# A change to a kernel

A Trainium2 kernel in Tile for eight cores. Each change is traced through the code before it is run; then its result is given, and at the end why.

## The inputs

From the reference program:

~~~python
kernel_name = 'mk_macaron_d1_jaxref_r8_fa618f'
_drawn_inputs = setup_float32
def setup_float32(seed: int=0):
    np.random.seed(seed)
    _w = jnp.asarray
    def _L0_attn_setup():
        import jax, jax.numpy as jnp
        import numpy as np
        EMBED_DIM = 128
        NUM_HEADS = 16
        HEAD_DIM = EMBED_DIM // NUM_HEADS
        KERNEL_SIZE = 64
        B, L = (2, 256)
        key = jax.random.key(0)
        ks = jax.random.split(key, 6)
        x = jax.random.normal(ks[0], (B, L, EMBED_DIM), dtype=jnp.float32)
        qkv_w = jax.random.normal(ks[1], (EMBED_DIM, 3 * EMBED_DIM), dtype=jnp.float32) / np.sqrt(EMBED_DIM)
        qkv_b = jnp.zeros((3 * EMBED_DIM,), dtype=jnp.float32)
        out_w = jax.random.normal(ks[2], (EMBED_DIM, EMBED_DIM), dtype=jnp.float32) / np.sqrt(EMBED_DIM)
        out_b = jnp.zeros((EMBED_DIM,), dtype=jnp.float32)
        proj = jax.random.normal(ks[3], (NUM_HEADS, HEAD_DIM, KERNEL_SIZE), dtype=jnp.float32) / np.sqrt(HEAD_DIM)
        return {'x': x, 'qkv_w': qkv_w, 'qkv_b': qkv_b, 'out_w': out_w, 'out_b': out_b, 'proj': proj}
    _L0_attn_in = _L0_attn_setup()
    def _L0_ffn_setup():
        import jax, jax.numpy as jnp
        import numpy as np
        B, S, D, F, E = (8, 128, 128, 512, 8)
        EPS = 1e-05
        key = jax.random.key(0)
        ks = jax.random.split(key, 4)
        s = 0.02
        return {'input_features': jax.random.normal(ks[0], (B, S, D), jnp.float32), 'centroids': jax.random.normal(ks[1], (E, D), jnp.float32) * 0.1, 'ln_g': jnp.ones((E, D), jnp.float32), 'ln_b': jnp.zeros((E, D), jnp.float32), 'w1': jax.random.normal(ks[2], (E, D, F), jnp.float32) * s, 'b1': jnp.zeros((E, F), jnp.float32), 'w2': jax.random.normal(ks[3], (E, F, D), jnp.float32) * s, 'b2': jnp.zeros((E, D), jnp.float32)}
    _L0_ffn_in = _L0_ffn_setup()
    _d = {'L0_attn_x': _L0_attn_in['x'], 'L0_attn_qkv_w': _L0_attn_in['qkv_w'], 'L0_attn_qkv_b': _L0_attn_in['qkv_b'], 'L0_attn_out_w': _L0_attn_in['out_w'], 'L0_attn_out_b': _L0_attn_in['out_b'], 'L0_attn_proj': _L0_attn_in['proj'], 'L0_ffn_centroids': _L0_ffn_in['centroids'], 'L0_ffn_ln_g': _L0_ffn_in['ln_g'], 'L0_ffn_ln_b': _L0_ffn_in['ln_b'], 'L0_ffn_w1': _L0_ffn_in['w1'], 'L0_ffn_b1': _L0_ffn_in['b1'], 'L0_ffn_w2': _L0_ffn_in['w2'], 'L0_ffn_b2': _L0_ffn_in['b2']}
    _x0 = _d['L0_attn_x']
    _d['L0_attn_x'] = jax.random.normal(jax.random.fold_in(jax.random.key(0), 1), (2, 1024, 128), dtype=_x0.dtype)
    del _x0
    return _d
def setup_float32(seed=0):
    import zlib
    import numpy as np
    out = dict(_drawn_inputs(seed))
    spreads = {'L0_attn_qkv_b': (0.0, 0.1),
     'L0_attn_out_b': (0.0, 0.1),
     'L0_ffn_ln_g': (1.0, 0.6),
     'L0_ffn_ln_b': (0.0, 2.0),
     'L0_ffn_b1': (0.0, 0.558),
     'L0_ffn_b2': (0.0, 0.1)}
    factors = {}
    for name, (base, spread) in spreads.items():
        noise = np.random.default_rng([zlib.crc32(name.encode()), seed]).standard_normal(out[name].shape)
        drawn = base * np.exp(spread * noise) if base else spread * noise
        out[name] = jnp.asarray(drawn.astype(out[name].dtype))
    for name, factor in factors.items():
        out[name] = (out[name] * factor).astype(out[name].dtype)
    return out
def setup_inputs():
    return {k: jnp.asarray(v).astype(jnp.bfloat16) for k, v in setup_float32(0).items()}
~~~

## The kernel

This version passes the check below. Lines that stand in the diff are not repeated here, as marked.

~~~python
from concourse import mybir
import concourse.bass as bass
BF = mybir.dt.bfloat16
# ... lines 4 to 9 stand in the diff
    return {"L0_attn_x": (("core_a"), ("core_b", "hbm"), None)}
def kernel(tc, ins, outs):
    nc = tc.nc
    v, act, pe, pool, sp = nc.vector, nc.scalar, nc.tensor, nc.gpsimd, nc.sync
    out = outs[0]
    X = ins["L0_attn_x"]
    with (
        tc.sbuf_pool(name="c", bufs=1) as cp,
        tc.sbuf_pool(name="w", bufs=1) as wp,
        tc.sbuf_pool(name="h", bufs=4) as hp,
        tc.sbuf_pool(name="s", bufs=2) as wk,
# ... lines 21 to 35 stand in the diff
        w2 = wp.tile([128, 8, 4, 128], BF, name="w2")
        qkvw = wp.tile([128, 384], BF, name="qkvw")
        def ldw(lo, hi):
# ... lines 39 to 46 stand in the diff
        act.preload_act_table_set("natural_log_exp_and_others")
        wz = cp.tile([128, 128], BF, name="wz")
        v.memset(wz[:], 0.0)
        ident = cp.tile([128, 128], BF, name="ident")
# ... lines 51 to 153 stand in the diff
                        pe.matmul(ps[:], h[:, c, t * 128:(t + 1) * 128], w2[:, e, c, :], start=(c == 0), stop=(c == 3))
                    if e == 7:
# ... lines 156 to 259 stand in the diff
            b = (j // 4) * 4
            if j > b:
                pool.memset(tbl[:, j, b:j], 1.0)
        wsel = cp.tile([128, 8], F32, name="wsel")
# ... lines 264 to 276 stand in the diff
        pool.tensor_tensor(cb[:], smT[:, 8:16], smT[:, 0:8], A.subtract)
        pool.tensor_scalar(cb[:], cb[:], 1.0 / 128, None, A.mult)
# ... lines 279 to 286 stand in the diff
        rr = wk.tile([128, 2], F32, name="arr")
        nb = wk.tile([128, 2], F32, name="anb")
        zb = wk.tile([128, 2, 128], BF, name="azb")
        for t in range(2):
            v.bn_stats(st[:, t, :], x2[:, t, :])
            v.bn_aggr(mv[:, t, :], st[:, t, :])
# ... lines 293 to 300 stand in the diff
            pe.transpose(pz[:, t, :], zb[:, t, :], ident[:])
        act.copy(zT[:].rearrange("p k t -> p t k"), pz[:])
# ... lines 303 to 324 stand in the diff
        for t in range(2):
            for p in range(8):
                rhs = va[:, t, 2 * p:2 * p + 2, :].rearrange("p h d -> p (h d)")
                pe.matmul(psS[:, 18 * p:18 * p + 18], kf[:, t, 128 * p:128 * p + 128], rhs,
                          start=False, stop=(t == 1), skip_group_check=True)
        for p in range(8):
            rhs = va[:, 0, 2 * p:2 * p + 2, :].rearrange("p h d -> p (h d)")
            pe.matmul(ps0[:, 18 * p:18 * p + 18], kf[:, 0, 128 * p:128 * p + 128], rhs, start=True, stop=True)
        send = wp.tile([128, 144], BF, name="send")
        every = wp.tile([128, 8, 144], BF, name="every")
        bm = bmask[:].rearrange("p a b c -> p (a b c)")
        v.tensor_tensor(send[:], psS[:], bm, A.mult)
        s0 = wp.tile([128, 144], BF, name="s0")
        with tc.collective(replica_groups=[list(range(8))], shared_outs=[every[:]], sems=1) as cc:
            (rsem,) = cc.sems
# ... lines 340 to 396 stand in the diff
            pj = pa.tile([128, 128], F32, name="pj", tag="acc")
# ... lines 398 to 414 stand in the diff
            inc = cc.remote_dma_broadcast_einops(alls[:].rearrange("p r t f -> p r (t f)"), x4[:].rearrange("p t f -> p (t f)"),
                                                 remote_sem=rsem, repeat="R p f -> S p R f")
            cc.wait_inc(rsem, inc, acquire=[alls[:]])
        o = out[:, :, :].flatten().rearrange("(r p f) -> p r f", r=8, p=128)
        af = alls[:].rearrange("p r t f -> p r (t f)")
        sp.dma_start(out=o[:, 0:4], in_=af[:, 0:4])
        act.dma_start(out=o[:, 4:8], in_=af[:, 4:8])
~~~

## The check

Each version is built for the chip and then run in the instruction-level simulator with its race detector on. The run must end, and the outputs must be finite and agree with the reference within bounds. A version can fail by a data race, a semaphore race, a deadlock, NaN or inf, wrong values, a read of memory that it has not written, or a refusal by the build. The simulator fills memory that was never written with NaN and refuses most reads of bytes that still belong to an earlier tile. Tile gives a tile its slot at its first write; tiles of one tag take their slots in the order in which the code first writes them, while other ready work may be reordered; a deadlock over slots is found when the kernel is built.

## Change 1, to the kernel above

~~~diff
--- before.py
+++ after.py
@@ -4,6 +4,7 @@
 F32 = mybir.dt.float32
 A = mybir.AluOpType
 AF = mybir.ActivationFunctionType
+ET = mybir.EngineType
 EPS = 1e-5
 BIG = 3.0e38
 def input_shard_spec():
@@ -21,15 +22,20 @@
         tc.psum_pool(name="big", bufs=4) as pb,
         tc.psum_pool(name="acc", bufs=2) as pa,
         tc.psum_pool(name="tp", bufs=2) as pt,
+        tc.manual_schedule(engines={ET.PE, ET.DVE, ET.Activation}),
     ):
         def big():
             return pb.tile([128, 512], F32, name="big", tag="big")
+        def warm(n, rhs, lhs=None):
+            ps = big()
+            for _ in range(n):
+                pe.matmul(ps[:, 0:128], wz[:], rhs, start=True, stop=True)
         x0 = wp.tile([128, 2, 128], BF, name="x0")
         sp.dma_start(out=x0[:].rearrange("p t f -> p (t f)"), in_=X[:, :, :].flatten().rearrange("(p f) -> p f", p=128))
         sm = wp.tile([24, 128], BF, name="sm")
         act.dma_start(out=sm[0:8, :], in_=ins["L0_ffn_ln_g"][:, :])
+        act.dma_start(out=sm[16:24, :], in_=ins["L0_ffn_centroids"][:, :])
         sp.dma_start(out=sm[8:16, :], in_=ins["L0_ffn_ln_b"][:, :])
-        act.dma_start(out=sm[16:24, :], in_=ins["L0_ffn_centroids"][:, :])
         b1r = wp.tile([8, 512], BF, name="b1r")
         sp.dma_start(out=b1r[:], in_=ins["L0_ffn_b1"][:, :])
         w1 = wp.tile([128, 8, 512], BF, name="w1")
@@ -39,8 +45,8 @@
             sp.dma_start(out=w1[:, lo:hi, :], in_=ins["L0_ffn_w1"][lo:hi, :, :].rearrange("e d f -> d e f"))
             sp.dma_start(out=w2[:, lo:hi, :, :], in_=ins["L0_ffn_w2"][lo:hi, :, :].rearrange("e (p c) d -> p e c d", c=4))
         ldw(0, 1)
+        ldw(1, 2)
         sp.dma_start(out=qkvw[:], in_=ins["L0_attn_qkv_w"][:, :])
-        ldw(1, 2)
         ldw(2, 4)
         ldw(4, 6)
         ldw(6, 8)
@@ -51,103 +57,133 @@
         v.memset(ident[:], 0.0)
         pool.affine_select(out=ident[:], in_=ident[:], compare_op=A.not_equal, fill=1.0, base=0,
                            pattern=[[-1, 128]], channel_multiplier=1)
+        one1 = cp.tile([128, 1], F32, name="one1")
+        v.memset(one1[:], 1.0)
+        hm = cp.tile([128, 4, 4], BF, name="hm")
+        v.memset(hm[:], 1.0)
         inv128 = cp.tile([1, 128], BF, name="inv128")
         v.memset(inv128[:], 1.0 / 128)
         ones = cp.tile([1, 128], BF, name="ones")
         v.memset(ones[:], 1.0)
-        zrow = cp.tile([1, 288], BF, name="zrow")
+        zrow = cp.tile([1, 144], BF, name="zrow")
         v.memset(zrow[:], 0.0)
-        one1 = cp.tile([128, 1], F32, name="one1")
-        v.memset(one1[:], 1.0)
-        cen = cp.tile([128, 128], BF, name="cen")
-        v.tensor_scalar(cen[:], ident[:], 1.0, -1.0 / 128, A.mult, A.add)
-        hm = cp.tile([128, 16], BF, name="hm")
-        v.memset(hm[:], 1.0)
-        pool.affine_select(out=hm[:], in_=hm[:], compare_op=A.is_ge, fill=0.0, base=0,
-                           pattern=[[-8, 16]], channel_multiplier=1)
-        pool.affine_select(out=hm[:], in_=hm[:], compare_op=A.is_ge, fill=0.0, base=7,
-                           pattern=[[8, 16]], channel_multiplier=-1)
         proj = wp.tile([128, 64], BF, name="proj")
         pool.dma_start(out=proj[:], in_=ins["L0_attn_proj"][:, :, :].rearrange("h d m -> (h d) m"))
         qkvb = wp.tile([128, 2], BF, name="qkvb")
         pool.dma_start(out=qkvb[:], in_=ins["L0_attn_qkv_b"][0:256].rearrange("(t p) -> p t", p=128))
         b2 = wp.tile([8, 128], BF, name="b2")
         pool.dma_start(out=b2[:], in_=ins["L0_ffn_b2"][:, :])
-        def warm(n, rhs):
-            pw0 = pb.tile([128, 512], F32, name="big", tag="big")
-            for _ in range(n):
-                pe.matmul(pw0[:, 0:128], wz[:], rhs, start=True, stop=True)
-        warm(38, wz[:])
+        pool.affine_select(out=hm[:], in_=hm[:], compare_op=A.is_ge, fill=0.0, base=0,
+                           pattern=[[-32, 4], [-8, 4]], channel_multiplier=1)
+        pool.affine_select(out=hm[:], in_=hm[:], compare_op=A.is_ge, fill=0.0, base=7,
+                           pattern=[[32, 4], [8, 4]], channel_multiplier=-1)
         smT = wp.tile([128, 24], F32, name="smT")
         smC = wp.tile([128, 8], BF, name="smC")
         Ch = wp.tile([128, 8], BF, name="Ch")
         Cl = wp.tile([128, 8], BF, name="Cl")
         b1f = wp.tile([128, 4, 8], F32, name="b1f")
         W1s = wp.tile([128, 8, 4, 128], BF, name="W1s")
-        def ffn(x, xo, folded):
-            st = wk.tile([128, 2, 6], F32, name="st")
-            mv = wk.tile([128, 2, 2], F32, name="mv")
-            vv = wk.tile([128, 2, 2], F32, name="vv")
-            rr = wk.tile([128, 2, 2], F32, name="rr")
-            nb = wk.tile([128, 2], F32, name="nb")
-            zb = wk.tile([128, 2, 128], BF, name="zb")
-            for t in range(2):
-                v.bn_stats(st[:, t, :], x[:, t, :])
-                v.bn_aggr(mv[:, t, :], st[:, t, :])
-            v.tensor_scalar(vv[:, 0, :], mv[:, :, 1], 1.0 + EPS, EPS * EPS, A.mult, A.add)
-            v.tensor_scalar(vv[:, 1, :], mv[:, :, 1], EPS, None, A.add)
-            vf, rf = vv[:].rearrange("p a b -> p (a b)"), rr[:].rearrange("p a b -> p (a b)")
-            act.activation(rf, vf, AF.Ln)
-            act.activation(rf, rf, AF.Exp, scale=-0.5)
-            pz = pt.tile([128, 2, 128], BF, name="pz", tag="tp")
-            for t in range(2):
-                if folded:
-                    v.scalar_tensor_tensor(nb[:, t:t + 1], mv[:, t, 0:1], rr[:, 0, t:t + 1], one1[:], A.mult, A.subtract)
-                    v.tensor_scalar(zb[:, t, :], x[:, t, :], rr[:, 0, t:t + 1], nb[:, t:t + 1], A.mult, A.subtract)
-                else:
-                    v.tensor_scalar(zb[:, t, :], x[:, t, :], mv[:, t, 0:1], rr[:, 0, t:t + 1], A.subtract, A.mult)
-                pe.transpose(pz[:, t, :], zb[:, t, :], ident[:])
-            zT = wk.tile([128, 256], BF, name="zT")
-            pzf = pz[:].rearrange("p t k -> p (t k)")
-            if folded:
-                act.copy(zT[:], pzf)
-                xe = [zT] * 8
-            else:
-                xe = [wk.tile([128, 256], BF, name=f"xe{e}", tag=f"xe{e}") for e in range(8)]
-                act.activation(xe[0][:], pzf, AF.Identity, scale=smT[:, 0:1], bias=smT[:, 8:9])
-                v.tensor_copy(zT[:], pzf)
-                v.tensor_scalar(xe[1][:], zT[:], smT[:, 1:2], smT[:, 9:10], A.mult, A.add)
-                for e in range(2, 8):
-                    pool.tensor_scalar(xe[e][:], zT[:], smT[:, e:e + 1], smT[:, 8 + e:9 + e], A.mult, A.add)
-            paff = pt.tile([128, 2, 8], F32, name="paff", tag="tp")
-            for t in range(2):
-                pe.matmul(paff[:, t, :], zT[:, 128 * t:128 * t + 128], Ch[:], start=True, stop=False)
-                pe.matmul(paff[:, t, :], zT[:, 128 * t:128 * t + 128], Cl[:], start=False, stop=True)
-            mx = wk.tile([128, 2, 8], F32, name="mx")
-            sc = wk.tile([128, 2, 8], F32, name="sc")
-            scb = wk.tile([128, 2, 8], BF, name="scb")
-            al = wk.tile([128, 2], F32, name="al")
-            ha = wk.tile([128, 2], F32, name="ha")
-            nr = wk.tile([128, 2], F32, name="nr")
-            hr = wk.tile([128, 2], F32, name="hr")
-            hb = wk.tile([128, 2], F32, name="hb")
-            base = wk.tile([128, 2, 128], F32, name="base")
-            v.scalar_tensor_tensor(nr[:], vv[:, 0, :], -1.0, rr[:, 0, :], A.mult, A.mult)
-            v.tensor_tensor(nr[:], nr[:], rr[:, 1, :], A.mult)
-            v.tensor_scalar(hr[:], rr[:, 1, :], 0.5, 1.0, A.mult, A.add)
-            v.scalar_tensor_tensor(hb[:], mv[:, :, 0], 0.5, rr[:, 1, :], A.mult, A.mult)
-            for t in range(2):
-                v.max(mx[:, t, :], paff[:, t, :])
-            for t in range(2):
-                act.activation(al[:, t:t + 1], mx[:, t, 0:1], AF.Exp, scale=nr[:, t:t + 1])
-            v.tensor_scalar(ha[:], al[:], 2.0, 2.0, A.mult, A.add)
-            v.reciprocal(ha[:], ha[:])
-            for t in range(2):
-                v.tensor_scalar(sc[:, t, :], paff[:, t, :], mx[:, t, 0:1], ha[:, t:t + 1], A.is_equal, A.mult)
-            for t in range(2):
-                v.tensor_scalar(base[:, t, :], x[:, t, :], hr[:, t:t + 1], hb[:, t:t + 1], A.mult, A.subtract)
-            cur = [base[:, t, :] for t in range(2)]
-            def down(e, h):
+        cen = cp.tile([128, 128], BF, name="cen")
+        class Ffn:
+            def stats(s, x):
+                s.x = x
+                s.st = wk.tile([128, 2, 6], F32, name="st")
+                s.mv = wk.tile([128, 2, 2], F32, name="mv")
+                s.vv = wk.tile([128, 2, 2], F32, name="vv")
+                s.rr = wk.tile([128, 2, 2], F32, name="rr")
+                for t in range(2):
+                    v.bn_stats(s.st[:, t, :], x[:, t, :])
+                for t in range(2):
+                    v.bn_aggr(s.mv[:, t, :], s.st[:, t, :])
+                v.tensor_scalar(s.vv[:, 0, :], s.mv[:, :, 1], 1.0 + EPS, EPS * EPS, A.mult, A.add)
+                v.tensor_scalar(s.vv[:, 1, :], s.mv[:, :, 1], EPS, None, A.add)
+                vf, rf = s.vv[:].rearrange("p a b -> p (a b)"), s.rr[:].rearrange("p a b -> p (a b)")
+                act.activation(rf, vf, AF.Ln)
+                act.activation(rf, rf, AF.Exp, scale=-0.5)
+            def norm(s, folded):
+                x, mv, rr = s.x, s.mv, s.rr
+                nb = wk.tile([128, 2], F32, name="nb")
+                zb = wk.tile([128, 2, 128], BF, name="zb")
+                s.pz = pt.tile([128, 2, 128], BF, name="pz", tag="tp")
+                for t in range(2):
+                    if folded:
+                        v.scalar_tensor_tensor(nb[:, t:t + 1], mv[:, t, 0:1], rr[:, 0, t:t + 1], one1[:], A.mult, A.subtract)
+                        v.tensor_scalar(zb[:, t, :], x[:, t, :], rr[:, 0, t:t + 1], nb[:, t:t + 1], A.mult, A.subtract)
+                    else:
+                        v.tensor_scalar(zb[:, t, :], x[:, t, :], mv[:, t, 0:1], rr[:, 0, t:t + 1], A.subtract, A.mult)
+                    pe.transpose(s.pz[:, t, :], zb[:, t, :], ident[:])
+                s.pzf = s.pz[:].rearrange("p t k -> p (t k)")
+                s.zT = wk.tile([128, 256], BF, name="zT")
+            def route_mm(s):
+                s.paff = pt.tile([128, 2, 8], F32, name="paff", tag="tp")
+                for t in range(2):
+                    pe.matmul(s.paff[:, t, :], s.zT[:, 128 * t:128 * t + 128], Ch[:], start=True, stop=False)
+                    pe.matmul(s.paff[:, t, :], s.zT[:, 128 * t:128 * t + 128], Cl[:], start=False, stop=True)
+            def route_pre(s):
+                s.nr = wk.tile([128, 2], F32, name="nr")
+                hr = wk.tile([128, 2], F32, name="hr")
+                hb = wk.tile([128, 2], F32, name="hb")
+                s.base = wk.tile([128, 2, 128], F32, name="base")
+                v.scalar_tensor_tensor(s.nr[:], s.vv[:, 0, :], -1.0, s.rr[:, 0, :], A.mult, A.mult)
+                v.tensor_tensor(s.nr[:], s.nr[:], s.rr[:, 1, :], A.mult)
+                v.tensor_scalar(hr[:], s.rr[:, 1, :], 0.5, 1.0, A.mult, A.add)
+                v.scalar_tensor_tensor(hb[:], s.mv[:, :, 0], 0.5, s.rr[:, 1, :], A.mult, A.mult)
+                for t in range(2):
+                    pool.tensor_scalar(s.base[:, t, :], s.x[:, t, :], hr[:, t:t + 1], hb[:, t:t + 1], A.mult, A.subtract)
+                s.cur = [s.base[:, t, :] for t in range(2)]
+            def route_max(s):
+                s.mx = wk.tile([128, 2, 8], F32, name="mx")
+                s.al = wk.tile([128, 2], F32, name="al")
+                for t in range(2):
+                    v.max(s.mx[:, t, :], s.paff[:, t, :])
+                for t in range(2):
+                    act.activation(s.al[:, t:t + 1], s.mx[:, t, 0:1], AF.Exp, scale=s.nr[:, t:t + 1])
+            def route_sel(s):
+                s.sc = wk.tile([128, 2, 8], F32, name="sc")
+                ha = wk.tile([128, 2], F32, name="ha")
+                v.tensor_scalar(ha[:], s.al[:], 2.0, 2.0, A.mult, A.add)
+                v.reciprocal(ha[:], ha[:])
+                for t in range(2):
+                    v.tensor_scalar(s.sc[:, t, :], s.paff[:, t, :], s.mx[:, t, 0:1], ha[:, t:t + 1], A.is_equal, A.mult)
+                s.scb = wk.tile([128, 2, 8], BF, name="scb")
+                v.tensor_copy(s.scb[:], s.sc[:])
+            def bias_a(s):
+                s.poh = pt.tile([8, 2, 128], BF, name="poh", tag="tp")
+                for t in range(2):
+                    pe.transpose(s.poh[:, t, :], s.scb[:, t, :], ident[:])
+                s.ohT = wk.tile([8, 2, 128], BF, name="ohT")
+                v.tensor_copy(s.ohT[:], s.poh[:])
+            def bias_b(s):
+                pb2 = pt.tile([128, 2, 128], F32, name="pb2", tag="tp")
+                for t in range(2):
+                    pe.matmul(pb2[:, t, :], s.ohT[:, t, :], b2[:], start=True, stop=True)
+                for t in range(2):
+                    o = wk.tile([128, 128], F32, name="run", tag=f"run{t}")[:]
+                    v.tensor_tensor(o, pb2[:, t, :], s.cur[t], A.add)
+                    s.cur[t] = o
+            def up(s, e, folded, rhs, dve):
+                h = hp.tile([128, 4, 256], BF, name="h")
+                for k in range(2):
+                    ps = big()
+                    for cc in range(2):
+                        c = 2 * k + cc
+                        wl = W1s[:, e, c, :] if folded else w1[:, e, :].rearrange("p (j c) -> p c j", c=4)[:, c, :]
+                        pe.matmul(ps[:, cc * 256:(cc + 1) * 256], wl, rhs, start=True, stop=True)
+                    if folded:
+                        o = h[:, 2 * k:2 * k + 2, :].rearrange("p c k -> p (c k)")
+                        if 2 * k in dve:
+                            v.tensor_scalar(o, ps[:], 0.0, None, A.max)
+                        else:
+                            act.activation(o, ps[:], AF.Relu)
+                        continue
+                    for cc in range(2):
+                        c = 2 * k + cc
+                        if c in dve:
+                            v.tensor_scalar(h[:, c, :], ps[:, cc * 256:(cc + 1) * 256], b1f[:, c, e:e + 1], 0.0, A.add, A.max)
+                        else:
+                            act.activation(h[:, c, :], ps[:, cc * 256:(cc + 1) * 256], AF.Relu, bias=b1f[:, c, e:e + 1])
+                return h
+            def down(s, e, h, xo):
                 for t in range(2):
                     ps = pa.tile([128, 128], F32, name="acc", tag="acc")
                     for c in range(4):
@@ -156,104 +192,86 @@
                         o = xo[:, t, :]
                     else:
                         o = wk.tile([128, 128], F32, name="run", tag=f"run{t}")[:]
-                    v.scalar_tensor_tensor(o, ps[:], sc[:, t, e:e + 1], cur[t], A.mult, A.add)
-                    cur[t] = o
-            prev = None
-            for e in range(8):
-                h = hp.tile([128, 4, 256], BF, name="h")
-                for k in range(2):
-                    ps = big()
-                    for cc in range(2):
-                        c = 2 * k + cc
-                        wl = W1s[:, e, c, :] if folded else w1[:, e, :].rearrange("p (j c) -> p c j", c=4)[:, c, :]
-                        pe.matmul(ps[:, cc * 256:(cc + 1) * 256], wl, xe[e][:], start=True, stop=True)
-                    if folded:
-                        o = h[:, 2 * k:2 * k + 2, :].rearrange("p c k -> p (c k)")
-                        if k == 0 or e in (0, 3, 6):
-                            act.activation(o, ps[:], AF.Relu)
-                        else:
-                            v.tensor_scalar(o, ps[:], 0.0, None, A.max)
-                        continue
-                    for cc in range(2):
-                        c = 2 * k + cc
-                        if c < 3:
-                            act.activation(h[:, c, :], ps[:, cc * 256:(cc + 1) * 256], AF.Relu, bias=b1f[:, c, e:e + 1])
-                        else:
-                            v.tensor_scalar(h[:, c, :], ps[:, cc * 256:(cc + 1) * 256], b1f[:, c, e:e + 1], 0.0, A.add, A.max)
-                if prev is not None:
-                    down(e - 1, prev)
-                prev = h
-                if e == 3:
-                    v.tensor_copy(scb[:], sc[:])
-                    poh = pt.tile([8, 2, 128], BF, name="poh", tag="tp")
-                    for t in range(2):
-                        pe.transpose(poh[:, t, :], scb[:, t, :], ident[:])
-                    ohT = wk.tile([8, 2, 128], BF, name="ohT")
-                    v.tensor_copy(ohT[:], poh[:])
-                    pb2 = pt.tile([128, 2, 128], F32, name="pb2", tag="tp")
-                    for t in range(2):
-                        pe.matmul(pb2[:, t, :], ohT[:, t, :], b2[:], start=True, stop=True)
-                    for t in range(2):
-                        o = wk.tile([128, 128], F32, name="run", tag=f"run{t}")[:]
-                        v.tensor_tensor(o, pb2[:, t, :], cur[t], A.add)
-                        cur[t] = o
-            down(7, prev)
-            warm(24, prev[:, 3, 0:128])
+                    v.scalar_tensor_tensor(o, ps[:], s.sc[:, t, e:e + 1], s.cur[t], A.mult, A.add)
+                    s.cur[t] = o
+        warm(24, wz[:])
+        f1 = Ffn()
+        f1.stats(x0)
         psm = pt.tile([128, 24], BF, name="psm", tag="tp")
         pe.transpose(psm[:], sm[:], ident[0:24, 0:24])
+        v.tensor_scalar(cen[:], ident[:], 1.0, -1.0 / 128, A.mult, A.add)
         v.tensor_copy(smT[:], psm[:])
         v.tensor_copy(smC[:], psm[:, 16:24])
         pcc = pt.tile([128, 8], F32, name="pcc", tag="tp")
         pe.matmul(pcc[:], cen[:], smC[:], start=True, stop=True)
-        v.tensor_copy(Ch[:], pcc[:])
-        v.tensor_tensor(Cl[:], pcc[:], Ch[:], A.subtract)
         pb1 = pt.tile([128, 4, 8], BF, name="pb1", tag="tp")
         for c in range(4):
             pe.transpose(pb1[:, c, :], b1r[:].rearrange("e (j c) -> e c j", c=4)[:, c, :], ident[0:8, 0:8])
+        f1.norm(False)
+        xe = [wk.tile([128, 256], BF, name=f"xe{e}", tag=f"xe{e}") for e in range(8)]
+        act.activation(xe[0][:], f1.pzf, AF.Identity, scale=smT[:, 0:1], bias=smT[:, 8:9])
+        v.tensor_copy(f1.zT[:], f1.pzf)
+        for e in range(2, 8):
+            pool.tensor_scalar(xe[e][:], f1.zT[:], smT[:, e:e + 1], smT[:, 8 + e:9 + e], A.mult, A.add)
         v.tensor_copy(b1f[:], pb1[:])
-        pw = pt.tile([128, 2, 128], BF, name="pw", tag="tp")
-        for k in range(2):
-            pe.transpose(pw[:, k, :], qkvw[:, k * 128:(k + 1) * 128], ident[:])
-        qb32 = wp.tile([128, 2], F32, name="qb32")
-        v.tensor_scalar(qb32[:], qkvb[:], 1.0 / 128, None, A.mult)
-        ssum = wp.tile([128, 2], F32, name="ssum")
-        v.tensor_reduce(ssum[:], pw[:], mybir.AxisListType.X, A.add)
-        v.scalar_tensor_tensor(qb32[:], ssum[:], -1.0 / 128, qb32[:], A.mult, A.add)
-        wT = wp.tile([128, 2, 128], BF, name="wT")
-        for k in range(2):
-            v.tensor_scalar(wT[:, k, :], pw[:, k, :], qb32[:, k:k + 1], None, A.add)
-        bd = wp.tile([128, 16, 64], BF, name="bd")
-        pool.tensor_tensor(bd[:], proj[:].unsqueeze(1).to_broadcast([128, 16, 64]),
-                           hm[:].unsqueeze(2).to_broadcast([128, 16, 64]), A.mult)
-        wqk = wp.tile([128, 2, 1024], BF, name="wqk")
-        for k in range(2):
-            for j in range(2):
-                ps = big()
-                pe.matmul(ps[:], wT[:, k, :], bd[:, 8 * j:8 * j + 8, :].rearrange("p h m -> p (h m)"), start=True, stop=True)
-                if j == 0:
-                    act.copy(wqk[:, k, 512 * j:512 * j + 512], ps[:])
-                else:
-                    v.tensor_copy(wqk[:, k, 512 * j:512 * j + 512], ps[:])
+        v.tensor_copy(Ch[:], pcc[:])
+        v.tensor_tensor(Cl[:], pcc[:], Ch[:], A.subtract)
+        v.tensor_scalar(xe[1][:], f1.zT[:], smT[:, 1:2], smT[:, 9:10], A.mult, A.add)
+        f1.route_pre()
         x2 = wp.tile([128, 2, 128], F32, name="x2")
-        ffn(x0, x2, False)
+        hh = {}
+        hh[0] = f1.up(0, False, xe[0][:], (3,))
+        f1.route_mm()
+        f1.route_max()
+        f1.route_sel()
+        for e in range(1, 8):
+            hh[e] = f1.up(e, False, xe[e][:], (2, 3) if e in (3, 6) else (3,))
+            f1.down(e - 1, hh[e - 1], x2)
+            if e == 2:
+                pw = pt.tile([128, 2, 128], BF, name="pw", tag="tp")
+                for k in range(2):
+                    pe.transpose(pw[:, k, :], qkvw[:, k * 128:(k + 1) * 128], ident[:])
+                qb32 = wp.tile([128, 2], F32, name="qb32")
+                hm4 = wp.tile([128, 4], F32, name="hm4")
+                ssum = wp.tile([128, 2], F32, name="ssum")
+                v.tensor_reduce(ssum[:], pw[:], mybir.AxisListType.X, A.add)
+                v.tensor_scalar(qb32[:], qkvb[:], 1.0 / 128, None, A.mult)
+                v.scalar_tensor_tensor(qb32[:], ssum[:], -1.0 / 128, qb32[:], A.mult, A.add)
+                v.tensor_reduce(hm4[:], hm[:].rearrange("p g j -> p j g"), mybir.AxisListType.X, A.add)
+            if e == 3:
+                wT = wp.tile([128, 2, 128], BF, name="wT")
+                for k in range(2):
+                    v.tensor_scalar(wT[:, k, :], pw[:, k, :], qb32[:, k:k + 1], None, A.add)
+                bd = wp.tile([128, 4, 64], BF, name="bd")
+                pool.tensor_tensor(bd[:], proj[:].unsqueeze(1).to_broadcast([128, 4, 64]),
+                                   hm4[:].unsqueeze(2).to_broadcast([128, 4, 64]), A.mult)
+            if e == 4:
+                f1.bias_a()
+            if e == 5:
+                f1.bias_b()
+        f1.down(7, hh[7], x2)
+        tri = cp.tile([128, 128], BF, name="tri")
+        pool.memset(tri[:], 1.0)
+        pool.affine_select(out=tri[:], in_=tri[:], compare_op=A.is_ge, fill=0.0, base=0,
+                           pattern=[[1, 128]], channel_multiplier=-1)
         neg = cp.tile([128, 4, 128], BF, name="neg")
         pool.memset(neg[:], 0.0)
         pool.affine_select(out=neg[:], in_=neg[:], compare_op=A.is_ge, fill=-BIG, base=0,
                            pattern=[[0, 4], [1, 128]], channel_multiplier=-1)
-        tri = cp.tile([128, 128], BF, name="tri")
-        pool.memset(tri[:], 1.0)
-        pool.affine_select(out=tri[:], in_=tri[:], compare_op=A.is_ge, fill=0.0, base=0,
-                           pattern=[[1, 128]], channel_multiplier=-1)
+        bmask = cp.tile([128, 8, 2, 9], BF, name="bmask")
+        pool.memset(bmask[:], 0.0)
+        pool.memset(bmask[0:64, :, 0, :], 1.0)
+        pool.memset(bmask[64:128, :, 1, :], 1.0)
+        va = cp.tile([128, 2, 16, 9], BF, name="va")
+        pool.memset(va[:], 1.0)
         vbr = wp.tile([1, 128], BF, name="vbr")
         pool.dma_start(out=vbr[:], in_=ins["L0_attn_qkv_b"][256:384].rearrange("(o p) -> o p", o=1))
         outw = wp.tile([128, 128], BF, name="outw")
         pool.dma_start(out=outw[:], in_=ins["L0_attn_out_w"][:, :])
         obr = wp.tile([1, 128], BF, name="obr")
         pool.dma_start(out=obr[:], in_=ins["L0_attn_out_b"][:].rearrange("(o p) -> o p", o=1))
-        bmask = cp.tile([128, 8, 2, 9], BF, name="bmask")
-        pool.memset(bmask[:], 0.0)
-        pool.memset(bmask[0:64, :, 0, :], 1.0)
-        pool.memset(bmask[64:128, :, 1, :], 1.0)
+        b1l = wp.tile([1, 4096], BF, name="b1l")
+        pool.dma_start(out=b1l[:], in_=ins["L0_ffn_b1"][:, :].rearrange("(o e) f -> o (e f)", o=1))
         tbl = cp.tile([128, 8, 8], F32, name="tbl")
         pool.memset(tbl[:], 0.0)
         for j in range(8):
@@ -264,13 +282,6 @@
         pid = pool.partition_id()
         pool.tensor_copy(wsel[:], tbl[:].rearrange("p a b -> p (a b)")[:, bass.ds(pid * 8, 8)])
         wI = cp.tile([128, 8, 128], BF, name="wI")
-        va = cp.tile([128, 2, 16, 9], BF, name="va")
-        pool.memset(va[:], 1.0)
-        wv = wp.tile([128, 128], BF, name="wv")
-        pv = pt.tile([128, 128], F32, name="pv", tag="tp")
-        pe.matmul(pv[:], cen[:], qkvw[:, 256:384], start=True, stop=False)
-        pe.matmul(pv[:], inv128[:], vbr[:], start=False, stop=True)
-        act.copy(wv[:], pv[:])
         pool.tensor_tensor(wI[:], ident[:].unsqueeze(1).to_broadcast([128, 8, 128]),
                            wsel[:].unsqueeze(2).to_broadcast([128, 8, 128]), A.mult)
         cb = wp.tile([128, 8], F32, name="cb")
@@ -279,8 +290,22 @@
         Me = wp.tile([128, 8, 128], BF, name="Me")
         for e in range(8):
             pool.tensor_scalar(Me[:, e, :], ident[:], smT[:, e:e + 1], cb[:, e:e + 1], A.mult, A.add)
-        b1l = wp.tile([1, 4096], BF, name="b1l")
-        pool.dma_start(out=b1l[:], in_=ins["L0_ffn_b1"][:, :].rearrange("(o e) f -> o (e f)", o=1))
+        wqk = wp.tile([128, 2, 1024], BF, name="wqk")
+        wqk_ps = []
+        for g in range(4):
+            ps = big()
+            wqk_ps.append(ps)
+            for k in range(2):
+                pe.matmul(ps[:, 256 * k:256 * k + 256], wT[32 * g:32 * g + 32, k, :],
+                          bd[32 * g:32 * g + 32, :, :].rearrange("p h m -> p (h m)"), start=True, stop=True)
+        pv = pt.tile([128, 128], F32, name="pv", tag="tp")
+        pe.matmul(pv[:], cen[:], qkvw[:, 256:384], start=True, stop=False)
+        pe.matmul(pv[:], inv128[:], vbr[:], start=False, stop=True)
+        wv = wp.tile([128, 128], BF, name="wv")
+        def wqk_evac(g):
+            act.copy(wqk[:, :, 256 * g:256 * g + 256], wqk_ps[g][:].rearrange("p (k m) -> p k m", k=2))
+        wqk_evac(0)
+        wqk_evac(1)
         st = wk.tile([128, 2, 6], F32, name="ast")
         mv = wk.tile([128, 2, 2], F32, name="amv")
         vv = wk.tile([128, 2], F32, name="avv")
@@ -293,8 +318,12 @@
         v.tensor_scalar(vv[:], mv[:, :, 1], EPS, None, A.add)
         act.activation(rr[:], vv[:], AF.Ln)
         act.activation(rr[:], rr[:], AF.Exp, scale=-0.5)
+        wqk_evac(2)
+        wqk_evac(3)
+        act.copy(wv[:], pv[:])
         pz = pt.tile([128, 2, 128], BF, name="pz", tag="tp")
         zT = wk.tile([128, 128, 2], BF, name="azT")
+        warm(12, hh[7][:, 3, 0:128])
         for t in range(2):
             v.scalar_tensor_tensor(nb[:, t:t + 1], mv[:, t, 0:1], rr[:, t:t + 1], one1[:], A.mult, A.subtract)
             v.tensor_scalar(zb[:, t, :], x2[:, t, :], rr[:, t:t + 1], nb[:, t:t + 1], A.mult, A.subtract)
@@ -303,22 +332,28 @@
         zTf = zT[:].rearrange("p k t -> p (k t)")
         pvv = pt.tile([128, 2, 128], F32, name="pvv", tag="tp")
         kf = wp.tile([128, 2, 1024], BF, name="kf")
-        n = 0
-        def relu(o, i):
-            nonlocal n
-            if n % 2 == 0:
+        def relu(on_act, o, i):
+            if on_act:
                 act.activation(o, i, AF.Relu)
             else:
                 v.tensor_scalar(o, i, 0.0, None, A.max)
-            n += 1
         for t in range(2):
             pe.matmul(pvv[:, t, :], zTf[:, 128 * t:128 * t + 128], wv[:], start=True, stop=True)
+        v.tensor_copy(va[:, :, :, 0:8], pvv[:].rearrange("p t (h d) -> p t h d", d=8))
         for t in range(2):
             for j in range(2):
                 ps = big()
                 pe.matmul(ps[:], zTf[:, 128 * t:128 * t + 128], wqk[:, 1, 512 * j:512 * j + 512], start=True, stop=True)
-                relu(kf[:, t, 512 * j:512 * j + 512], ps[:])
-        v.tensor_copy(va[:, :, :, 0:8], pvv[:].rearrange("p t (h d) -> p t h d", d=8))
+                relu(j == 0, kf[:, t, 512 * j:512 * j + 512], ps[:])
+        fT = [wp.tile([128, 8, 256], BF, name="qT"), wp.tile([128, 8, 256], BF, name="kT")]
+        def qk(g):
+            for k in range(2):
+                ps = big()
+                for cc2 in range(2):
+                    p = 2 * g + cc2
+                    pe.matmul(ps[:, cc2 * 256:cc2 * 256 + 256], wqk[:, k, p * 128:p * 128 + 128], zTf, start=True, stop=True)
+                relu(k == 0, fT[k][:, 2 * g:2 * g + 2, :].rearrange("p a b -> p (a b)"), ps[:])
+        qk(0)
         psS = pt.tile([128, 144], F32, name="psS", tag="tp")
         ps0 = pt.tile([128, 144], F32, name="ps0", tag="tp")
         pe.matmul(psS[:], zrow[:, 0:128], zrow[:, 0:144], start=True, stop=False, skip_group_check=True)
@@ -340,57 +375,78 @@
             inc = cc.remote_dma_broadcast_einops(every[:], send[:], remote_sem=rsem, repeat="R p f -> S p R f")
             cc.wait_inc(rsem, inc, acquire=[every[:]])
         v.tensor_tensor(s0[:], ps0[:], bm, A.mult)
-        fT = [wp.tile([128, 8, 256], BF, name="qT"), wp.tile([128, 8, 256], BF, name="kT")]
-        for g in range(4):
-            for k in range(2):
-                ps = big()
-                for cc2 in range(2):
-                    p = 2 * g + cc2
-                    pe.matmul(ps[:, cc2 * 256:cc2 * 256 + 256], wqk[:, k, p * 128:p * 128 + 128], zTf, start=True, stop=True)
-                relu(fT[k][:, 2 * g:2 * g + 2, :].rearrange("p a b -> p (a b)"), ps[:])
-        po = pa.tile([128, 2, 16, 9], F32, name="po", tag="acc")
-        pe.matmul(po[:].rearrange("p a b c -> p (a b c)"), zrow[:, 0:128], zrow[:, 0:288], start=True, stop=False, skip_group_check=True)
-        for g in range(2):
-            for t in range(2):
-                for hh in range(2):
-                    ps = big()
-                    on_act = hh == 0
-                    if on_act:
-                        pe.matmul(ps[:], ident[:], neg[:].rearrange("p a b -> p (a b)"), start=True, stop=False, skip_group_check=True)
-                    sl = slice(64 * hh, 64 * hh + 64)
-                    for k in range(4):
-                        p = 4 * g + k
-                        pe.matmul(ps[:, 128 * k:128 * k + 128], fT[1][sl, p, 128 * t:128 * t + 128],
-                                  fT[0][sl, p, 128 * t:128 * t + 128], start=not on_act, stop=True, skip_group_check=True)
-                    P = hp.tile([128, 4, 128], BF, name="P")
-                    if on_act:
-                        act.activation(P[:].rearrange("p a b -> p (a b)"), ps[:], AF.Relu)
-                    else:
-                        v.tensor_tensor(P[:], ps[:].rearrange("p (a b) -> p a b", a=4),
-                                        tri[:].unsqueeze(1).to_broadcast([128, 4, 128]), A.mult)
-                    for k in range(4):
-                        h = 2 * (4 * g + k) + hh
-                        pe.matmul(po[:, t, h, :], P[:, k, :], va[:, t, h, :], start=False, stop=False, skip_group_check=True)
-        pp = pt.tile([128, 144], F32, name="pp", tag="tp")
-        for r in range(8):
-            pe.matmul(pp[:], wI[:, r, :], every[:, r, :], start=(r == 0), stop=(r == 7))
-        sp0 = wp.tile([128, 144], BF, name="sp0")
-        sp1 = wp.tile([128, 144], BF, name="sp1")
-        act.copy(sp0[:], pp[:])
-        v.tensor_tensor(sp1[:], pp[:], s0[:], A.add)
-        for t, s in ((0, sp0), (1, sp1)):
+        qk(1)
+        qk(2)
+        qk(3)
+        po = [pa.tile([128, 16, 9], F32, name="po", tag="acc") for _ in range(2)]
+        for t in range(2):
+            pe.matmul(po[t][:].rearrange("p b c -> p (b c)"), zrow[:, 0:128], zrow[:, 0:144], start=True, stop=False, skip_group_check=True)
+        def scores(t, g, hh_):
+            ps = big()
+            on_act = hh_ == 0
+            if on_act:
+                pe.matmul(ps[:], ident[:], neg[:].rearrange("p a b -> p (a b)"), start=True, stop=False, skip_group_check=True)
+            sl = slice(64 * hh_, 64 * hh_ + 64)
+            for k in range(4):
+                p = 4 * g + k
+                pe.matmul(ps[:, 128 * k:128 * k + 128], fT[1][sl, p, 128 * t:128 * t + 128],
+                          fT[0][sl, p, 128 * t:128 * t + 128], start=not on_act, stop=True, skip_group_check=True)
+            P = hp.tile([128, 4, 128], BF, name="P")
+            if on_act:
+                act.activation(P[:].rearrange("p a b -> p (a b)"), ps[:], AF.Relu)
+            else:
+                v.tensor_tensor(P[:], ps[:].rearrange("p (a b) -> p a b", a=4),
+                                tri[:].unsqueeze(1).to_broadcast([128, 4, 128]), A.mult)
+            return P
+        def apply(t, g, hh_, P):
+            for k in range(4):
+                h = 2 * (4 * g + k) + hh_
+                pe.matmul(po[t][:, h, :], P[:, k, :], va[:, t, h, :], start=False, stop=False, skip_group_check=True)
+        sps = [wp.tile([128, 144], BF, name="sp0"), wp.tile([128, 144], BF, name="sp1")]
+        def inter(t):
             for p in range(8):
-                pe.matmul(po[:, t, 2 * p:2 * p + 2, :].rearrange("p h d -> p (h d)"), fT[0][:, p, 128 * t:128 * t + 128],
-                          s[:, 18 * p:18 * p + 18], start=False, stop=True, skip_group_check=True)
+                pe.matmul(po[t][:, 2 * p:2 * p + 2, :].rearrange("p h d -> p (h d)"), fT[0][:, p, 128 * t:128 * t + 128],
+                          sps[t][:, 18 * p:18 * p + 18], start=False, stop=True, skip_group_check=True)
         rec = wk.tile([128, 2, 16], F32, name="rec")
         ctx = wk.tile([128, 2, 16, 8], BF, name="ctx")
-        v.tensor_scalar(rec[:], po[:, :, :, 8], 1e-6, None, A.add)
-        v.reciprocal(rec[:], rec[:])
+        def normalise(t):
+            v.tensor_scalar(rec[:, t, :], po[t][:, :, 8], 1e-6, None, A.add)
+            v.reciprocal(rec[:, t, :], rec[:, t, :])
+            v.tensor_tensor(ctx[:, t, :, :], po[t][:, :, 0:8], rec[:, t, :].unsqueeze(2).to_broadcast([128, 16, 8]), A.mult)
+        units = [(t, g, hh_) for t in range(2) for g in range(2) for hh_ in range(2)]
+        Ps = {}
+        for i, u in enumerate(units):
+            Ps[u] = scores(*u)
+            if i >= 2:
+                apply(*units[i - 2], Ps[units[i - 2]])
+            if i == 6:
+                pp = pt.tile([128, 144], F32, name="pp", tag="tp")
+                for r in range(8):
+                    pe.matmul(pp[:], wI[:, r, :], every[:, r, :], start=(r == 0), stop=(r == 7))
+                act.copy(sps[0][:], pp[:])
+                v.tensor_tensor(sps[1][:], pp[:], s0[:], A.add)
         pc = pt.tile([128, 2, 128], BF, name="pc", tag="tp")
-        for t in range(2):
-            v.tensor_tensor(ctx[:, t, :, :], po[:, t, :, 0:8], rec[:, t, :].unsqueeze(2).to_broadcast([128, 16, 8]), A.mult)
+        inter(0)
+        normalise(0)
+        apply(*units[6], Ps[units[6]])
+        apply(*units[7], Ps[units[7]])
+        inter(1)
+        normalise(1)
+        fold_ps = {}
+        def fold_mm(e):
+            ps = big()
+            fold_ps[e] = ps
+            pe.matmul(ps[:], Me[:, e, :], w1[:, e, :], start=True, stop=False)
+            pe.matmul(ps[:], inv128[:], b1l[:, e * 512:(e + 1) * 512], start=False, stop=True)
+        def fold_evac(e):
+            act.copy(W1s[:, e, :, :], fold_ps[e][:].rearrange("p (j c) -> p c j", c=4))
+        for e in range(2):
+            fold_mm(e)
+        for t in range(2):
             pe.transpose(pc[:, t, :], ctx[:, t, :, :].rearrange("p h d -> p (h d)"), ident[:])
         cT = wk.tile([128, 128, 2], BF, name="cT")
+        fold_evac(0)
+        fold_evac(1)
         act.copy(cT[:].rearrange("p k t -> p (k t)"), pc[:].rearrange("p t k -> p (t k)"))
         x3 = wp.tile([128, 2, 128], F32, name="x3")
         for t in range(2):
@@ -398,17 +454,36 @@
             pe.matmul(pj[:], ones[:], obr[:], start=True, stop=False)
             pe.matmul(pj[:], cT[:, :, t], outw[:], start=False, stop=True)
             v.tensor_tensor(x3[:, t, :], pj[:], x2[:, t, :], A.add)
-        for e in range(8):
-            ps = big()
-            pe.matmul(ps[:], Me[:, e, :], w1[:, e, :], start=True, stop=False)
-            pe.matmul(ps[:], inv128[:], b1l[:, e * 512:(e + 1) * 512], start=False, stop=True)
-            src = ps[:].rearrange("p (j c) -> p c j", c=4)
-            if e % 2 == 0:
-                act.copy(W1s[:, e, :, :], src)
-            else:
-                v.tensor_copy(W1s[:, e, :, :], src)
+        for e in range(2, 6):
+            fold_mm(e)
+        for e in range(2, 4):
+            fold_evac(e)
+        f2 = Ffn()
+        f2.stats(x3)
+        for e in range(4, 6):
+            fold_evac(e)
+        f2.norm(True)
+        act.copy(f2.zT[:], f2.pzf)
+        f2.route_mm()
+        f2.route_pre()
+        f2.route_max()
         x4 = wp.tile([128, 2, 128], BF, name="x4")
-        ffn(x3, x4, True)
+        zT2 = f2.zT[:]
+        g = {}
+        g[0] = f2.up(0, True, zT2, ())
+        f2.route_sel()
+        fold_mm(6)
+        fold_mm(7)
+        fold_evac(6)
+        fold_evac(7)
+        for e in range(1, 8):
+            g[e] = f2.up(e, True, zT2, (2,) if e in (1, 3, 4, 5, 6, 7) else ())
+            f2.down(e - 1, g[e - 1], x4)
+            if e == 3:
+                f2.bias_a()
+            if e == 5:
+                f2.bias_b()
+        f2.down(7, g[7], x4)
         alls = wp.tile([128, 8, 2, 128], BF, name="alls")
         with tc.collective(replica_groups=[list(range(8))], shared_outs=[alls[:]], sems=1) as cc:
             (rsem,) = cc.sems
~~~

### Trace

1. The diff, hunk by hunk.
 - `ET` is added, for the engine names of hunk two.
 - `tc.manual_schedule(engines={ET.PE, ET.DVE, ET.Activation})` is entered, `warm` moves up, and the DMA of the centroids into `sm[16:24]` moves ahead of the `ln_b` one.
 - `ldw(1, 2)` moves ahead of the `qkvw` load.
 - `hm` becomes [128, 4, 4], `zrow` becomes 144 wide, and `ffn` becomes class `Ffn`. The setup work on `psm`, `pcc`, `pb1` is interleaved with `f1.norm`. All of these use tag "tp" with `bufs=2`.
 - `bd` shrinks to four heads and `hm4` is new. Projection work moves into the expert loop.
 - `wqk` is built from 32-row slices into four "big" tiles, and its evacuations are split.
 - `relu` takes `on_act`, `qk(g)` is new, and the `va` copy moves up.
 - `po` becomes two "acc" tiles, with `scores`, `apply`, `inter`, `normalise`. The folding of `W1s` is split into `fold_mm` and `fold_evac` around the second FFN.

2. DMA order and setup. `sm` rows 0:8, 8:16 and 16:24 are still all written before `pe.transpose(psm[:], sm[:], ...)`. Swapping loads changes no destination. `one1`, `ident`, `wz` are written before `warm(24, wz[:])` and `norm`. This closes.

3. `hm`, `hm4`, `bd`. The first pattern value is c − 32g − 8j ≥ 0 and the second is 7 − c + 32g + 8j ≥ 0, so exactly one (g, j) is 1 for each partition c. The sum over g in `hm4` leaves j = (c mod 32) // 8. `bd` for partition c keeps head j of its own group. For g = 3 the matmul contracts partitions 96:128 and writes 256 columns, heads 12 to 15. At k = 1 the output is `ps[:, 256:512]`, still inside one 2 KiB bank. Do different row tiles meet in one bank? Each g has its own `big()` tile, so two row groups never share a bank. The layout closes.

4. "big" slots, four. The four `wqk_ps` tiles fill them; the next user is `warm(12, ...)`, whose slot is freed by `wqk_evac(0)`, which stands earlier in the ScalarE text. For the fold, tiles 0 and 1 are evacuated before `fold_mm(2)` to `fold_mm(5)` is followed by further demand. `f2.up(0)` needs the slots of 2 and 3, evacuated earlier; `fold_mm(6)` and `fold_mm(7)` need those of 4 and 5, also earlier. No circular wait appears here.

5. "acc" slots, two. `po` takes both. The first `pj` waits until `normalise(0)` has read `po[0]`, and the second waits for `po[1]`. Both calls stand ahead of the `pj` matmuls on VectorE. `inter(0)` follows `apply` of units 0 to 3, which happen at i = 2 to 5; units 4 and 5 follow at i = 6 and 7, and 6 and 7 explicitly. Every head is applied once.

6. "tp" slots, two, in the order of first writes: `psm`, `pcc`, `pb1`, `f1.pz`, `paff`, `pw` and so on.
 - `psm` takes slot 0. Its readers are `v.tensor_copy(smT[:], psm[:])` and `v.tensor_copy(smC[:], psm[:, 16:24])`.
 - `pcc` takes slot 1, written by `pe.matmul(pcc[:], cen[:], smC[:], ...)`.
 - `pb1` needs a free slot; the two copies of `psm` are finished earlier in text, so it takes slot 0.
 - `f1.pz` is first written by `pe.transpose(s.pz[:, t, :], zb[:, t, :], ident[:])` inside `f1.norm(False)`.
 
 Which of `pcc` and `pb1` is free by then? The readers of `pcc` are `v.tensor_copy(Ch[:], pcc[:])` and `v.tensor_tensor(Cl[:], pcc[:], Ch[:], A.subtract)`. The only reader of `pb1` is `v.tensor_copy(b1f[:], pb1[:])`. No reader of either stands before the `f1.norm` call.

7. The VectorE text after `smC` runs: the `zb` pair in `norm`, `v.tensor_copy(f1.zT[:], f1.pzf)`, `v.tensor_copy(b1f[:], pb1[:])`, `Ch`, `Cl`. The `zT` copy reads `pz`, so it waits for the transposes. The transposes wait for a slot, freed only by the `b1f` copy or by `Cl`. Both stand behind the `zT` copy on the same engine.
 Could the scheduler lift `b1f` or `Ch` ahead of the `zT` copy? Ordinary ready work may be reordered, and both depend only on finished PE work. However, the new `tc.manual_schedule` names PE and DVE, and the whole rewrite interleaves instructions by hand, so those engines are read as keeping the written order. The Trainium skill, on the PSUM page, states that the VectorE queue is strict FIFO, so nothing overtakes at run time either.
 The cycle is therefore `pz` transpose → slot of `pb1` or `pcc` → `b1f` or `Cl` → `zT` copy → `pz` transpose.

8. Could a third bank break the cycle? `tc.psum_pool(name="tp", bufs=2)` is unchanged. "big" 4, "acc" 2 and "tp" 2 make eight 2 KiB banks, the whole of PSUM. The `pz` tile carries `tag="tp"`. The first FFN in the old text began only after `Ch`, `Cl` and `b1f` had been traced, so the old order freed both slots first. Nothing in the new text does so.

9. Later "tp" turns, briefly. `paff` follows `Ch`/`Cl` and `b1f` in text. `pw` at e = 2 is last read at e = 3 by `wT`, before `poh` at e = 4. `psS` is read by `send` and `ps0` by `s0`, both before `pp` and `pc`. These turns would go round.

10. Weighing. The riskiest other access is the row-tiled `wqk` build, closed by a separate bank per g. The finding of steps 6 and 7 is met first, at the fourth "tp" tile, and depends on no timing, but on written order being kept for DVE. The forecast is a slot deadlock, which the build would report as it allocates.

Verdict before the run: it deadlocks (chance of passing: 6 in 100).

### Result

The version deadlocked.

~~~text
concourse.bass_interp.DeadlockException: Deadlock detected!
Tile pz_223 (needed by I-225, InstMatmult from kernel.py::114) is waiting for a slot of tag 'tp' of pool 'tp' (bufs=2); all of that tag's slots are held by pb1_216, pcc_214.
If the tiles on a line above must be live at the same time, raise bufs= for their tag or give some of them another tag.
Core 0, ins I-227, InstMatmult from kernel.py::114 deadlocked waiting for instruction I-225, InstMatmult from kernel.py::114 to start in instruction I-227
Core 0, ins I-237, InstActivation from kernel.py::212 deadlocked waiting for instruction I-225, InstMatmult from kernel.py::114 to complete in instruction I-237
Core 0, ins I-237, InstActivation from kernel.py::212 deadlocked waiting for instruction I-227, InstMatmult from kernel.py::114 to complete in instruction I-237
Core 0, ins I-238, InstTensorCopy from kernel.py::213 deadlocked waiting for instruction I-237, InstActivation from kernel.py::212 to complete in instruction I-238
Core 0, ins I-238, InstTensorCopy from kernel.py::213 deadlocked waiting for instruction I-225, InstMatmult from kernel.py::114 to complete in instruction I-238
Core 0, ins I-238, InstTensorCopy from kernel.py::213 deadlocked waiting for instruction I-227, InstMatmult from kernel.py::114 to complete in instruction I-238
Core 0, ins I-239, InstTensorScalarPtr from kernel.py::215 deadlocked waiting for instruction I-238, InstTensorCopy from kernel.py::213 to complete in instruction I-239
Core 0, ins I-240, InstTensorScalarPtr from kernel.py::215 deadlocked waiting for instruction I-238, InstTensorCopy from kernel.py::213 to complete in instruction I-240
Core 0, ins I-242, InstTensorScalarPtr from kernel.py::215 deadlocked waiting fo
~~~

## Trying a fix

Steps 6 and 7 found it: pz_223 (I-225) waits for a "tp" slot held by pb1_216 and pcc_214, while the copies that free them follow the zT copy. Reading pcc into Ch and Cl before f1.norm(False) frees the older slot; paff can then follow b1f.

~~~diff
--- before.py
+++ after.py
@@ -208,4 +208,6 @@
         for c in range(4):
             pe.transpose(pb1[:, c, :], b1r[:].rearrange("e (j c) -> e c j", c=4)[:, c, :], ident[0:8, 0:8])
+        v.tensor_copy(Ch[:], pcc[:])
+        v.tensor_tensor(Cl[:], pcc[:], Ch[:], A.subtract)
         f1.norm(False)
         xe = [wk.tile([128, 256], BF, name=f"xe{e}", tag=f"xe{e}") for e in range(8)]
@@ -215,6 +217,4 @@
             pool.tensor_scalar(xe[e][:], f1.zT[:], smT[:, e:e + 1], smT[:, 8 + e:9 + e], A.mult, A.add)
         v.tensor_copy(b1f[:], pb1[:])
-        v.tensor_copy(Ch[:], pcc[:])
-        v.tensor_tensor(Cl[:], pcc[:], Ch[:], A.subtract)
         v.tensor_scalar(xe[1][:], f1.zT[:], smT[:, 1:2], smT[:, 9:10], A.mult, A.add)
         f1.route_pre()
~~~

Ch and Cl depend only on the finished pcc matmul, so they run before the zb work and free one of the two slots for pz. paff then needs only b1f or the pz readers, all earlier in text. The patch adds no tile and no bank. The remaining risk is a fault the deadlock hid, in the row-tiled wqk build or the later hand-ordered slots; a recount of "big", "acc" and "tp" finds no further cycle. Chance of passing: 85 in 100.

The patched version passed the check.

The run confirms that one freed slot is enough: the whole kernel passes in the simulator, and the patched version was not run on a chip. The patch cures the cycle. It gives up a little of the interleaving, since two VectorE instructions now stand ahead of the `zb` work. By the code, moving `v.tensor_copy(b1f[:], pb1[:])` alone would also free a slot for `pz`; no run tested that.

## Why change 1 failed

The error message shows the wait: a tile waits while all slots of its tag are held, and only the last uses of the holders can free one. Here the last readers of both holders stand on VectorE behind an instruction that needs the waiting tile, and one of them ahead of it would have been enough. Before the change there was no `tc.manual_schedule`, and the `Ch`, `Cl` and `b1f` copies all stood ahead of `ffn(x0, x2, False)`.

On a chip. The build stops while the instructions are being ordered, so no program exists and nothing reaches a chip.

The trace in hindsight. Steps 6 and 7 decided it, and both hold.

Step 7 rested partly on a guess, that `tc.manual_schedule` keeps the written order on the engines it names; no printed line defines it. Both results agree with it: the build deadlocked with the ready copies written late and passed with two of them written early.

The pass of the patched version settles steps 3, 4, 5 and 9 in the simulator: the row-sliced `wqk` build gives right values, and the `big`, `acc` and later `tp` turns all go round. The trace named no second fault.

To carry over. When work is interleaved by hand under a manual schedule, list each tag's tiles in order of first write, and check that, for the next tile, at least one holder of a slot can finish its last use without waiting for that tile. That use must not stand, in the kept order of its engine, behind an instruction that waits for the next tile, directly or through another engine.
